# Depthwise convolution: steady-state share of taps seeded by ScalarE and GpSimd reduced from two to one, with VectorE side-task positions moved to match

A Trainium2 kernel in raw Bass, reviewed for correctness before it was run.

## The reference

~~~python
import numpy as np
import jax
import jax.numpy as jnp
def _softmax(x, axis=-1):
    return jax.nn.softmax(x, axis=axis)
def _gelu(x):
    return jax.nn.gelu(x, approximate=True)
def _silu(x):
    return jax.nn.silu(x)
def _sigmoid(x):
    return jax.nn.sigmoid(x)
def _layernorm(x, axis=-1, eps=1e-05):
    m = jnp.mean(x, axis=axis, keepdims=True)
    v = jnp.var(x, axis=axis, keepdims=True)
    return (x - m) / jnp.sqrt(v + eps)
def _scatter_add(tgt, idx, src, axis=0):
    return tgt.at[idx].add(src)
def _segment_sum(src, seg, n):
    return jax.ops.segment_sum(src, seg, n)
kernel_name = 'mk_metaformer_d1_conv_nchw512_r2_c18b30'
def setup_inputs(seed: int=0):
    np.random.seed(seed)
    _w = jnp.asarray
    def _rec_inputs():
        import jax
        import jax.numpy as jnp
        _gk = jax.random.key(seed)
        x = -0.0003929 + 0.9999 * jax.random.normal(jax.random.fold_in(_gk, 1), (8, 256, 32, 32), jnp.float32)
        return x
    x = _rec_inputs()
    def _L0_conv_setup():
        import jax, jax.numpy as jnp
        import numpy as np
        DIM = 8
        EPS_ATT = 1e-15
        BN_EPS = 1e-05
        def conv2d(x, w, groups=1, padding=0):
            return jax.lax.conv_general_dilated(x, w, window_strides=(1, 1), padding=[(padding, padding), (padding, padding)], dimension_numbers=('NCHW', 'OIHW', 'NCHW'), feature_group_count=groups)
        key = jax.random.key(seed)
        ks = jax.random.split(key, 8)
        B, C, H, W = (8, 256, 32, 32)
        TD = 256
        s = lambda k, shape, fan: jax.random.normal(k, shape, jnp.float32) * (1.0 / np.sqrt(fan))
        return {'x': jax.random.normal(ks[0], (B, C, H, W), jnp.float32), 'qkv_w': s(ks[1], (3 * TD, C, 1, 1), C), 'agg_dw_w': s(ks[2], (3 * TD, 1, 5, 5), 25), 'agg_pw_w': s(ks[3], (3 * TD, 3 * TD // (3 * 32), 1, 1), 8), 'proj_w': s(ks[4], (C, 2 * TD, 1, 1), 2 * TD), 'bn_gamma': jnp.ones((C,), jnp.float32), 'bn_beta': jnp.zeros((C,), jnp.float32), 'bn_mean': jax.random.normal(ks[5], (C,), jnp.float32) * 0.1, 'bn_var': jax.random.uniform(ks[6], (C,), jnp.float32, 0.5, 1.5)}
    _L0_conv_all = _L0_conv_setup()
    _L0_conv_in = {k: v for k, v in _L0_conv_all.items() if k in ('qkv_w', 'agg_dw_w', 'agg_pw_w', 'proj_w', 'bn_gamma', 'bn_beta', 'bn_mean', 'bn_var')}
    del _L0_conv_all
    def _L0_ffn_setup():
        import jax, jax.numpy as jnp
        import numpy as np
        N_CONST = 6
        PARTITIONS_OF_6 = [(6,), (5, 1), (4, 2), (4, 1, 1), (3, 3), (3, 2, 1), (3, 1, 1, 1), (2, 2, 2), (2, 2, 1, 1), (2, 1, 1, 1, 1), (1, 1, 1, 1, 1, 1)]
        N_EXPERTS = 6
        TOP_K = 2
        def _partition_weights():
            w = np.zeros((len(PARTITIONS_OF_6), N_EXPERTS), dtype=np.float32)
            for i, partition in enumerate(PARTITIONS_OF_6):
                for j, part in enumerate(partition):
                    if j < N_EXPERTS:
                        w[i, j] = part / N_CONST
            return jnp.asarray(w)
        key = jax.random.key(seed)
        ks = jax.random.split(key, 6)
        B, S, D, F, E, P = (32, 1024, 256, 341, 6, 11)
        scale_in = 1.0 / np.sqrt(D)
        scale_hid = 1.0 / np.sqrt(F)
        return {'x': jax.random.normal(ks[0], (B, S, D), dtype=jnp.float32), 'router_w': jax.random.normal(ks[1], (P, D), dtype=jnp.float32) * scale_in, 'W1': jax.random.normal(ks[2], (E, D, F), dtype=jnp.float32) * scale_in, 'b1': jax.random.normal(ks[3], (E, F), dtype=jnp.float32) * 0.01, 'W2': jax.random.normal(ks[4], (E, F, D), dtype=jnp.float32) * scale_hid, 'b2': jax.random.normal(ks[5], (E, D), dtype=jnp.float32) * 0.01}
    _L0_ffn_all = _L0_ffn_setup()
    _L0_ffn_in = {k: v for k, v in _L0_ffn_all.items() if k in ('router_w', 'W1', 'b1', 'W2', 'b2')}
    del _L0_ffn_all
    return {'x': x, 'L0_conv_qkv_w': _L0_conv_in['qkv_w'], 'L0_conv_agg_dw_w': _L0_conv_in['agg_dw_w'], 'L0_conv_agg_pw_w': _L0_conv_in['agg_pw_w'], 'L0_conv_proj_w': _L0_conv_in['proj_w'], 'L0_conv_bn_gamma': _L0_conv_in['bn_gamma'], 'L0_conv_bn_beta': _L0_conv_in['bn_beta'], 'L0_conv_bn_mean': _L0_conv_in['bn_mean'], 'L0_conv_bn_var': _L0_conv_in['bn_var'], 'L0_ffn_router_w': _L0_ffn_in['router_w'], 'L0_ffn_W1': _L0_ffn_in['W1'], 'L0_ffn_b1': _L0_ffn_in['b1'], 'L0_ffn_W2': _L0_ffn_in['W2'], 'L0_ffn_b2': _L0_ffn_in['b2']}
def reference(x, L0_conv_qkv_w, L0_conv_agg_dw_w, L0_conv_agg_pw_w, L0_conv_proj_w, L0_conv_bn_gamma, L0_conv_bn_beta, L0_conv_bn_mean, L0_conv_bn_var, L0_ffn_router_w, L0_ffn_W1, L0_ffn_b1, L0_ffn_W2, L0_ffn_b2):
    import jax
    import jax.numpy as jnp
    def _L0_conv_ref(x, qkv_w, agg_dw_w, agg_pw_w, proj_w, bn_gamma, bn_beta, bn_mean, bn_var):
        import jax, jax.numpy as jnp
        import numpy as np
        DIM = 8
        EPS_ATT = 1e-15
        BN_EPS = 1e-05
        def conv2d(x, w, groups=1, padding=0):
            return jax.lax.conv_general_dilated(x, w, window_strides=(1, 1), padding=[(padding, padding), (padding, padding)], dimension_numbers=('NCHW', 'OIHW', 'NCHW'), feature_group_count=groups)
        B, _, H, W = x.shape
        qkv = conv2d(x, qkv_w)
        dw_groups = agg_dw_w.shape[0]
        pw_groups = qkv.shape[1] // agg_pw_w.shape[1]
        agg = conv2d(qkv, agg_dw_w, groups=dw_groups, padding=2)
        agg = conv2d(agg, agg_pw_w, groups=pw_groups)
        ms = jnp.concatenate([qkv, agg], axis=1)
        n_h = ms.shape[1] // (3 * DIM)
        t = ms.reshape(B, n_h, 3 * DIM, H * W).transpose(0, 1, 3, 2)
        q = jax.nn.relu(t[..., :DIM])
        k = jax.nn.relu(t[..., DIM:2 * DIM])
        v = t[..., 2 * DIM:]
        v = jnp.concatenate([v, jnp.ones(v.shape[:-1] + (1,), v.dtype)], axis=-1)
        kv = jnp.einsum('bhnd,bhne->bhde', k, v)
        out = jnp.einsum('bhnd,bhde->bhne', q, kv)
        out = out[..., :-1] / (out[..., -1:] + EPS_ATT)
        out = out.transpose(0, 1, 3, 2).reshape(B, n_h * DIM, H, W)
        out = conv2d(out, proj_w)
        inv = jax.lax.rsqrt(bn_var + BN_EPS) * bn_gamma
        out = out * inv[:, None, None] + (bn_beta - bn_mean * inv)[:, None, None]
        return out
    def _L0_ffn_ref(x, router_w, W1, b1, W2, b2):
        import jax, jax.numpy as jnp
        import numpy as np
        N_CONST = 6
        PARTITIONS_OF_6 = [(6,), (5, 1), (4, 2), (4, 1, 1), (3, 3), (3, 2, 1), (3, 1, 1, 1), (2, 2, 2), (2, 2, 1, 1), (2, 1, 1, 1, 1), (1, 1, 1, 1, 1, 1)]
        N_EXPERTS = 6
        TOP_K = 2
        def _partition_weights():
            w = np.zeros((len(PARTITIONS_OF_6), N_EXPERTS), dtype=np.float32)
            for i, partition in enumerate(PARTITIONS_OF_6):
                for j, part in enumerate(partition):
                    if j < N_EXPERTS:
                        w[i, j] = part / N_CONST
            return jnp.asarray(w)
        pw = _partition_weights()
        token_repr = x.mean(axis=1)
        logits = token_repr @ router_w.T
        probs = jax.nn.softmax(logits, axis=-1)
        topk_vals, topk_idx = jax.lax.top_k(probs, TOP_K)
        topk_vals = topk_vals / topk_vals.sum(axis=-1, keepdims=True)
        expert_weights = jnp.einsum('bk,bke->be', topk_vals, pw[topk_idx])
        expert_weights = jnp.where(expert_weights > 1e-06, expert_weights, 0.0)
        h = jax.nn.gelu(jnp.einsum('bsd,edf->ebsf', x, W1) + b1[:, None, None, :], approximate=False)
        out_e = jnp.einsum('ebsf,efd->ebsd', h, W2) + b2[:, None, None, :]
        return jnp.einsum('be,ebsd->bsd', expert_weights, out_e)
    def _gn(v, G=32, eps=1e-05):
        B_, C_, H_, W_ = v.shape
        g = v.reshape(B_, G, C_ // G, H_, W_)
        m = jnp.mean(g, axis=(2, 3, 4), keepdims=True)
        s = jnp.var(g, axis=(2, 3, 4), keepdims=True)
        return ((g - m) / jnp.sqrt(s + eps)).reshape(v.shape)
    def _ln_c(v, eps=1e-06):
        m = jnp.mean(v, axis=1, keepdims=True)
        s = jnp.var(v, axis=1, keepdims=True)
        return (v - m) / jnp.sqrt(s + eps)
    def _ln_t(v, eps=1e-05):
        m = jnp.mean(v, axis=-1, keepdims=True)
        s = jnp.var(v, axis=-1, keepdims=True)
        return (v - m) / jnp.sqrt(s + eps)
    def _to_tokens(v):
        B_, C_, H_, W_ = v.shape
        return v.reshape(B_, C_, H_ * W_).transpose(0, 2, 1)
    def _from_tokens(t, like):
        B_, C_, H_, W_ = like.shape
        return t.transpose(0, 2, 1).reshape(B_, C_, H_, W_)
    x = x + _L0_conv_ref(_ln_c(x), L0_conv_qkv_w, L0_conv_agg_dw_w, L0_conv_agg_pw_w, L0_conv_proj_w, L0_conv_bn_gamma, L0_conv_bn_beta, L0_conv_bn_mean, L0_conv_bn_var)
    t = _to_tokens(x)
    t = t + _L0_ffn_ref(_ln_t(t), L0_ffn_router_w, L0_ffn_W1, L0_ffn_b1, L0_ffn_W2, L0_ffn_b2)
    x = _from_tokens(t, x)
    return x
_drawn_inputs = setup_inputs
def setup_inputs(seed=0):
    import zlib
    import numpy as np
    out = dict(_drawn_inputs(seed))
    spreads = {'L0_conv_bn_gamma': (1.0, 0.6), 'L0_conv_bn_beta': (0.0, 0.1)}
    factors = {'L0_conv_bn_var': 17.264, 'L0_ffn_b1': 8.0, 'L0_ffn_b2': 8.0, 'L0_conv_agg_pw_w': 2.971}
    for name, (base, spread) in spreads.items():
        noise = np.random.default_rng([zlib.crc32(name.encode()), seed]).standard_normal(out[name].shape)
        drawn = base * np.exp(spread * noise) if base else spread * noise
        out[name] = jnp.asarray(drawn.astype(out[name].dtype))
    for name, factor in factors.items():
        out[name] = (out[name] * factor).astype(out[name].dtype)
    return out
~~~

## The kernel before

This version passed the check below.

Parts that the change does not touch are left out, as marked.

~~~python
import numpy as np
from contextlib import ExitStack
import concourse.bass as bass
from concourse import mybir
F32 = mybir.dt.float32
F16 = mybir.dt.float16
U32 = mybir.dt.uint32
ALU = mybir.AluOpType
ACT = mybir.ActivationFunctionType
AX_X = mybir.AxisListType.X
P = 128
B, C, HH, WW = 8, 256, 32, 32
T = HH * WW
CT = C // P
QKV = 3 * C
QT = QKV // P
DIM = 8
TAPS = 5
E, F = 6, 341
FT = (E * F + P - 1) // P
NP_ = 11
CH = 512
NCH = T // CH
TT = T // P
HG = P // DIM
RD = P + HG
WB = 2
GB = 4
LAG = 3
X_SCALE, W_SCALE, G_SCALE = 256.0, 64.0, 16.0
EARLY = 0
LN_C_EPS, LN_T_EPS, ATT_EPS, BN_EPS = 1e-6, 1e-5, 1e-15, 1e-5
CENTER = (TAPS // 2) * TAPS + TAPS // 2
LAST_TAP = CENTER + 1
BASE_TAPS = [CENTER + TAPS, CENTER - TAPS, CENTER - 1, CENTER + 2 * TAPS, CENTER - 2 * TAPS, CENTER - 2,
             CENTER + TAPS + 1, CENTER - TAPS - 1]
def base_taps(first, m):
    return (0 if m < 2 else len(BASE_TAPS)) if first else 2
def tap_order(first, pair):
    skip = BASE_TAPS[:base_taps(first, 2 * pair)] + [CENTER, LAST_TAP]
    return [CENTER] + [t for t in range(TAPS * TAPS) if t not in skip] + [LAST_TAP, None]
def tap_ops(first, pair):
    return sum(2 * len(tap_order(first, p)) for p in range(pair))
def schedule(a, d, c, f):
    o = []
    first_f = EARLY if f and not d and c else 0
    last_f = EARLY if f and d and not a else 0
    features = [(0, n) for n in range(first_f, NCH * FT)] if f else []
    features += [(1, n) for n in range(last_f)]
    todo = list(features)
    def second(k):
        e, n = features[k]
        o.append(("second", n, e))
        if n % FT == FT - 1:
            o.append(("final", n // FT))
    def ffn(k):
        for _ in range(k):
            if todo and (todo[0][0] == 0 or o.count(("exp",))):
                k = len(features) - len(todo)
                e, n = todo.pop(0)
                o.append(("ffn", n, e))
                if k > 0:
                    o.append(("gsplit", features[k - 1][1], features[k - 1][0]))
                if k >= LAG:
                    second(k - LAG)
    def with_base(items):
        for item in items:
            o.append(item)
            o.extend(waiting[:at_a_time])
            del waiting[:at_a_time]
    def qkv(m):
        with_base(("qkv", m, ch) for ch in range(NCH))
    def agg(*ms):
        o.extend(("agg", m, ch) for m in ms for ch in range(NCH))
    first = d and not c
    waiting = [("base", 1, m, i) for m in range(2, QT) for i in range(base_taps(first, m))] if d else []
    at_a_time = 6 if first else 1
    def spread_out(items, every):
        for n, item in enumerate(items):
            o.append(item)
            if n % every == every - 1:
                ffn(1)
    if d:
        qkv(4)
        qkv(5)
    ffn(1)
    if a:
        o.extend([("squares", 0), ("sums", 0)])
    if a and not d:
        o.append(("weights", 0))
    if c:
        agg(4, 5)
        at_a_time = 2
        with_base([("kv", 1, 0), ("kv", 1, 1)])
        at_a_time = 1
        o.append(("mask", 1))
    if a:
        o.append(("stats", 0, 0))
    ffn(1)
    if a:
        o.extend([("stats", 0, 1), ("rnorm", 0)])
    if c:
        spread_out([("att", 1, t) for t in range(TT)], 1)
        o.append(("scale", 1))
    ffn(1)
    if a:
        o.extend([("rbc", 0, ch) for ch in range(NCH)] + [("apply", 0)])
    if a and not d:
        o.append(("weights", 1))
    ffn(1)
    if c:
        o.extend(("back", 1, ch, g) for ch in range(NCH) for g in range(2))
    if a:
        o.extend([("high", 0), ("low", 0)])
    if c:
        with_base(("proj", ch, m) for ch in range(NCH) for m in range(CT))
    if d:
        o.append(("relu_q",))
        spread_out([("tok", t) for t in range(2)], 1)
    if c:
        o.extend([("squares", 1), ("sums", 1)])
    if d:
        spread_out([("tok", t) for t in range(2, TT)], 1)
        with_base([("kv", 0, 0), ("kv", 0, 1)])
        o.append(("mask", 0))
    if c:
        o.extend([("stats", 1, 0), ("rnorm", 1)])
    ffn(1)
    if d:
        spread_out([("att", 0, t) for t in range(TT)], 1)
        o.append(("scale", 0))
    if c:
        o.extend([("rbc", 1, ch) for ch in range(NCH)] + [("apply", 1)])
    ffn(2)
    if d:
        o.extend(("back", 0, ch, g) for ch in range(NCH) for g in range(2))
    if c:
        o.extend([("high", 1), ("low", 1)])
    ffn(1)
    if c:
        o.append(("usum",))
    if a:
        qkv(0)
        qkv(1)
    if c:
        o.append(("logits",))
    ffn(1)
    o.extend(waiting)
    if d:
        agg(0, 1)
    waiting = [("base", 0, m, i) for m in range(2) for i in range(base_taps(not d, m))] if a else []
    ffn(2)
    if a:
        qkv(2)
    if d:
        with_base(("agg", m, ch) for m in (2, 3) for ch in range(NCH))
    o.extend(waiting)
    if c and not a:
        o.append(("exp",))
    ffn(len(todo))
    if f:
        o.append(("gsplit", features[-1][1], features[-1][0]))
        second(len(features) - LAG)
    for ch in range(NCH):
        if a:
            o.append(("qkv", 3, ch))
        if f:
            second(len(features) - LAG + 1 + ch)
    if c and a:
        o.append(("exp",))
    return o
BANKED = ("qkv", "agg", "kv", "stats", "rbc", "att", "back", "proj", "tok", "logits", "ffn")
def fills(order):
    return {it: n for n, it in enumerate([it for it in order if it[0] in BANKED])}
def past(s, k):
    return not isinstance(s, int) or s >= k
def build(nc, x, w_qkv, w_dw, w_pw, w_proj, bn, bn_rows, w_router, w1, b1, w2, b2, parts, out):
    with ExitStack() as ctx:
        def sb(name, shape, dt=F32):
            return ctx.enter_context(nc.sbuf_tensor(name, shape, dt))
        def sem(name):
            return ctx.enter_context(nc.semaphore(name))
        wqh, wql = (sb(n, [P, CT, QKV], F16) for n in ("wqh", "wql"))
        w1h, w1l = (sb(n, [P, CT, FT * P], F16) for n in ("w1h", "w1l"))
        w2h, w2l = (sb(n, [P, FT, C], F16) for n in ("w2h", "w2l"))
        wp = sb("wp", [P, 2 * CT, C])
        pw = sb("pw", [P, QT, P])
        dww = sb("dww", [P, QT, TAPS * TAPS])
        b1s = sb("b1s", [P, FT])
        b2s = sb("b2s", [P, CT, E])
        rws = sb("rws", [P, CT, NP_])
        pws = sb("pws", [P, FT + E, NP_])
        bnc = sb("bnc", [P, 4, CT])
        ident = sb("ident", [P, P])
        blk = sb("blk", [P, P])
        hm = sb("hm", [P, HG])
        mean_w = sb("mean_w", [P, P])
        spread = sb("spread", [P, P])
        iota11 = sb("iota11", [P, NP_])
        pbias = sb("pbias", [P, CT])
        xa = sb("xa", [P, CT, T])
        nrm = sb("nrm", [P, CT, T])
        xh, xl = (sb(n, [P, CT, T], F16) for n in ("xh", "xl"))
        yrs = [sb(f"yr{i}", [P, CT, T]) for i in range(2)]
        ths, tls = ([sb(f"{n}{i}", [P, CT, T], F16) for i in range(2)] for n in ("th", "tl"))
        rb = sb("rb", [P, T])
        qkvs = sb("qkvs", [P, QT, T])
        dwo = sb("dwo", [P, QT, T])
        qr = sb("qr", [P, 2, T])
        kt = sb("kt", [P, TT, 2, P])
        vt = sb("vt", [P, TT, 2, P + 2])
        ac = sb("ac", [P, 2, T])
        kvr = sb("kvr", [P, 2, P + 1])
        kvm = sb("kvm", [P, 2, RD])
        tapb = sb("tapb", [P, 2, T])
        den = sb("den", [P, TT, 2, HG])
        sum_b = sb("sum_b", [P, 2, CH])
        hb = sb("hb", [P, GB, CH])
# ... lines 219 to 239 left out
        dacc = ctx.enter_context(nc.psum_tensor("dacc", [P, 2, T], F32))
        acc = ctx.enter_context(nc.psum_tensor("acc", [P, CT, CH], F32))
        wbk = [ctx.enter_context(nc.psum_tensor(f"wbk{i}", [P, CH], F32)) for i in range(WB)]
# ... lines 243 to 282 left out
        exp_made = sem("exp_made")
        route = sem("route")
        g_high = sem("g_high")
        g_scaled = sem("g_scaled")
# ... lines 287 to 293 left out
        SEED = 4
        NB = CT * NCH
        ROUTE = 13
        block = ctx.enter_context(nc.Block())
        KINDS = [(1, 0, 0, 0), (1, 1, 0, 0), (1, 1, 1, 0), (1, 1, 1, 1), (0, 1, 1, 1), (0, 0, 1, 1), (0, 0, 0, 1)]
        FULL = KINDS[3]
        ORD = {k: schedule(*k) for k in KINDS}
        FIL = {k: fills(o) for k, o in ORD.items()}
        NF = {k: len(f) for k, f in FIL.items()}
        assert all(n % WB == 0 for n in NF.values()) and B % 2 == 0
        def tail(kind, s, it):
            before = FULL if kind == FULL and past(s, 4) else KINDS[KINDS.index(kind) - 1]
            return NF[before] - (FIL[before][it] + 1)
        def is_first(j):
            return isinstance(j, int) and j == 0
        def taps_done(j, pair):
            if is_first(j):
                return tap_ops(True, pair)
            return j * tap_ops(False, QT // 2) + (tap_ops(True, QT // 2) - tap_ops(False, QT // 2)
                                                  + tap_ops(False, pair))
        def base_done(j, m):
            def before(first, m):
                return sum(base_taps(first, i) for i in range(m))
            if is_first(j):
                return before(True, m)
            return j * before(False, QT) + (before(True, QT) - before(False, QT) + before(False, m))
        def drained_qkv(kind, s, base, d, m):
            if d == 1 and m < 4:
                return base - tail(kind, s, ("qkv", m, NCH - 1))
            return base + (FIL[kind]["qkv", m, NCH - 1] + 1)
        def clip(tap):
            dy, dx = tap // TAPS - TAPS // 2, tap % TAPS - TAPS // 2
            oy, iy, ny = max(0, -dy), max(0, dy), HH - abs(dy)
            ox, ix, nx = max(0, -dx), max(0, dx), WW - abs(dx)
            return (slice(oy, oy + ny), slice(ox, ox + nx)), (slice(iy, iy + ny), slice(ix, ix + nx))
        def final_first(kind):
            o = ORD[kind]
            return kind[3] and o.index(("final", 0)) < o.index(("proj", 0, 0))
        def run_steps(eng, step, peeled=4):
            base = 0
# ... lines 334 to 341 left out
            for s in range(peeled + 2 * pairs, B + 3):
                kind = KINDS[max(3, 4 + s - B)]
                step(kind, s, s % 2, base)
                base += NF[kind]
# ... lines 346 to 386 left out
        def _(pe):
# ... lines 388 to 508 left out
            def split_product(dst, wh, wl, dh, dl, m, c):
                parts = [(w, d, k) for w, d in ((wh, dh), (wh, dl), (wl, dh)) for k in range(CT)]
                for i, (w, d, k) in enumerate(parts):
                    last = nc.tensor.matmul(dst, w[:, k, m * P:(m + 1) * P], d[:, k, c * CH:(c + 1) * CH],
                                            start=(i == 0), stop=(i == len(parts) - 1))
                return last
            def second(kind, jf, base, f):
                c, t = f // FT, f % FT
# ... lines 517 to 528 left out
        def _(act):
            act.wait_ge(consts_made, 1)
            act.sem_inc(acc_drained, SEED)
            def step(kind, s, par, base):
# ... lines 533 to 538 left out
                for it in ORD[kind]:
# ... lines 540 to 555 left out
                    if what == "base":
# ... lines 557 to 559 left out
                        x3 = qkvs[:, m, :].rearrange("p (y x) -> p y x", x=WW)
                        w = dww[:, m, BASE_TAPS[i]:BASE_TAPS[i] + 1]
                        if i == 0:
                            act.wait_ge(bank_drained, drained_qkv(kind, s, base, d, m))
                            (oy, ox), (iy, ix) = clip(BASE_TAPS[0])
                            d3 = dwo[:, m, :].rearrange("p (y x) -> p y x", x=WW)
                            ins = nc.scalar.activation(d3[:, oy, :], x3[:, iy, :], ACT.Copy, scale=w)
# ... lines 567 to 572 left out
                    if what == "high":
                        L = it[1]
# ... lines 575 to 579 left out
                    if what == "gsplit":
                        f, e = it[1:]
                        if f == 0:
                            act.wait_ge(route, (jf + e) * ROUTE + ROUTE)
                        act.wait_ge(bank_drained, base + (FIL[kind]["ffn", f, e] + 1))
                        w = ewg[1 - par if e == 0 else par][:, f % FT:f % FT + 1]
                        nc.scalar.activation(gh[:, f % GB, :], hb[:, f % GB, :], ACT.Copy, scale=w).then_inc(g_high, 1)
                        continue
                    if what == "squares":
                        L = it[1]
# ... lines 590 to 693 left out
        def _(pool):
# ... lines 695 to 737 left out
                pool.wait_ge(ln_chain[L], jj * 4 + 3)
                nc.gpsimd.tensor_tensor(sv[L][:, 3, :], sv[L][:, 2, :], mhalf[:], ALU.pow).then_inc(ln_chain[L], 1)
                pool.wait_ge(ln_chain[L], jj * 4 + 4)
                nc.gpsimd.tensor_tensor(rb[:].rearrange("p (t n) -> p t n", n=P),
                                        ident[:].unsqueeze(1).to_broadcast([P, TT, P]),
                                        sv[L][:, 3, :].unsqueeze(2).to_broadcast([P, TT, P]),
                                        ALU.mult).then_inc(diag_made[L], 1)
            def norm_apply(L, src, kind, base):
                pool.wait_ge(bank_drained, base + (FIL[kind]["rbc", L, NCH - 1] + 1))
                for m in range(CT):
                    nc.gpsimd.tensor_tensor(nrm[:, m, :], src[:, m, :], rb[:, :], ALU.mult).then_inc(normed[L], 1)
            def mask_kv(h, kind, base):
                pool.wait_ge(bank_drained, base + (FIL[kind]["kv", h, 1] + 1))
                pool.sem_inc(pool_gate, 1)
                for g in range(2):
                    nc.gpsimd.tensor_tensor(kvm[:, g, 0:P], kvr[:, g, 0:P], blk[:], ALU.mult).then_inc(kvm_made[h], 1)
                    nc.gpsimd.tensor_scalar(kvm[:, g, P:RD], hm[:], kvr[:, g, P:P + 1], 0.0, ALU.mult, ALU.add
                                            ).then_inc(kvm_made[h], 1)
            def scale_att(h, jj):
                for c in range(NCH):
                    pool.wait_ge(rden_made[h], jj * 2 + (c + 1))
                    tl = slice(c * (CH // P), (c + 1) * (CH // P))
                    v = kt[:, tl].rearrange("p t g (h i) -> p (t g h) i", i=DIM)
                    r = den[:, tl].rearrange("p t g h -> p (t g h)").unsqueeze(2).to_broadcast([P, CH // P * 2 * HG, DIM])
                    nc.gpsimd.tensor_tensor(v, v, r, ALU.mult).then_inc(att_scaled[h], 1)
            def lows(L, jj, high, low):
                for m in range(CT):
                    pool.wait_ge(high_made[L], jj * 2 + (m + 1))
                    nc.gpsimd.tensor_tensor(low[:, m, :], nrm[:, m, :], high[:, m, :], ALU.subtract
                                            ).then_inc(low_made[L], 1)
            def step(kind, s, par, base):
                j = s - 2
                jf = s - 3
                for it in ORD[kind]:
                    what = it[0]
                    if what == "sums":
                        norm_sums(it[1], s, (s, j)[it[1]], (xa, yrs[par])[it[1]])
                    elif what == "base":
                        d, m, i = it[1:]
                        done = base_done(s - d, m)
                        pool.wait_ge(tap_scaled, done + (i + 1))
                        d3 = dwo[:, m, :].rearrange("p (y x) -> p y x", x=WW)
                        if i == 0:
                            pool.sem_inc(pool_gate, 1)
                            ins = nc.gpsimd.memset(d3[:, HH - 1:HH, :], 0.0)
                        else:
                            pool.wait_ge(tap_added, done + i)
                            (oy, ox), (iy, ix) = clip(BASE_TAPS[i])
                            t3 = tapb[:, i % 2, :].rearrange("p (y x) -> p y x", x=WW)
                            ins = nc.gpsimd.tensor_tensor(d3[:, oy, ox], d3[:, oy, ox], t3[:, iy, ix], ALU.add)
                        ins.then_inc(tap_added, 1)
                    elif what == "low":
                        L = it[1]
                        lows(L, (s, j)[L], (xh, ths[par])[L], (xl, tls[par])[L])
                    elif what == "rnorm":
                        norm_scale(it[1], (s, j)[it[1]], (LN_C_EPS, LN_T_EPS)[it[1]], kind, base)
                    elif what == "apply":
                        L = it[1]
                        norm_apply(L, (xa, yrs[par])[L], kind, base)
                    elif what == "mask":
                        mask_kv(it[1], kind, base)
                    elif what == "scale":
                        scale_att(it[1], s - 1 - it[1])
                    elif what == "proj":
                        c, m = it[1:]
                        if c == 0 and m == 0:
                            pool.wait_ge(yr_loaded, j * 16 + 16)
                        pool.wait_ge(bank_drained, base + (FIL[kind][it] + 1))
                        v = yrs[par][:, m, c * CH:(c + 1) * CH]
                        nc.gpsimd.tensor_tensor(v, v, sum_b[:, m, :], ALU.add).then_inc(y_made, 1)
                    elif what == "final":
                        c = it[1]
                        for m in range(CT):
                            pool.wait_ge(acc_drained, jf * NB + (SEED + c * CT + m + 1))
                            v = yrs[1 - par][:, m, c * CH:(c + 1) * CH]
                            nc.gpsimd.tensor_tensor(v, v, sum_b[:, m, :], ALU.add).then_inc(out_made, 1)
                    elif what == "gsplit":
                        f, e = it[1:]
                        pool.wait_ge(g_high, (jf + e) * (NCH * FT) + (f + 1))
                        pool.sem_inc(pool_gate, 1)
                        nc.gpsimd.tensor_scalar(hb[:, f % GB, :], hb[:, f % GB, :], ewg[1 - par if e == 0 else par][:, f % FT:f % FT + 1],
                                                0.0, ALU.mult, ALU.add).then_inc(g_scaled, 1)
                        pool.wait_ge(g_scaled, (jf + e) * (NCH * FT) + (f + 1))
                        nc.gpsimd.tensor_tensor(gl[:, f % GB, :], hb[:, f % GB, :], gh[:, f % GB, :], ALU.subtract
                                                ).then_inc(g_low, 1)
            run_steps(pool, step)
        @block.vector
        def _(dve):
            dve.wait_ge(q_means, 1)
            for k in range(CT):
                nc.vector.tensor_tensor(wqr[:, k, 0:CH], wqr[:, k, 0:CH], wbk[0][:], ALU.subtract).then_inc(q_centred, 1)
                nc.vector.tensor_tensor(wqr[:, k, CH:QKV], wqr[:, k, CH:QKV], wbk[1][:, 0:QKV - CH], ALU.subtract
                                        ).then_inc(q_centred, 1)
            dve.wait_ge(bn_loaded, 64)
            nc.vector.tensor_scalar(bnr[:, 1, :], bnr[:, 1, :], BN_EPS, None, ALU.add).then_inc(setup_dve, 1)
            nc.vector.tensor_scalar(bnc[:, 3, :], bnc[:, 3, :], BN_EPS, None, ALU.add).then_inc(setup_dve, 1)
            dve.wait_ge(q_high, 1)
            nc.vector.scalar_tensor_tensor(out=wql[:], in0=wqr, scalar=W_SCALE, in1=wqh[:],
                                           op0=ALU.mult, op1=ALU.subtract).then_inc(q_split, 1)
            dve.wait_ge(w1_means, 1)
            for k in range(CT):
                nc.vector.tensor_tensor(w1r[:, k, :], w1r[:, k, :], dacc[:].rearrange("p a n -> p (a n)"), ALU.subtract
                                        ).then_inc(w1_centred, 1)
                nc.vector.tensor_tensor(rws[:, k, :], rws[:, k, :], acc[:, 0, 0:NP_], ALU.subtract
                                        ).then_inc(w1_centred, 1)
            dve.wait_ge(bn_root, 2)
            nc.vector.reciprocal(bnr[:, 1, :], bnr[:, 1, :]).then_inc(setup_dve, 1)
            nc.vector.reciprocal(bnc[:, 3, :], bnc[:, 3, :]).then_inc(setup_dve, 1)
            dve.wait_ge(setup_dve, 4)
            nc.vector.tensor_tensor(bnr[:, 0, :], bnr[:, 0, :], bnr[:, 1, :], ALU.mult).then_inc(setup_dve, 1)
            nc.vector.tensor_tensor(bnc[:, 0, :], bnc[:, 0, :], bnc[:, 3, :], ALU.mult).then_inc(setup_dve, 1)
            dve.wait_ge(setup_dve, 6)
            nc.vector.tensor_tensor(bnc[:, 2, :], bnc[:, 2, :], bnc[:, 0, :], ALU.mult).then_inc(setup_dve, 1)
            nc.vector.tensor_tensor(wp[:], wp[:], bnr[:, 0, :].unsqueeze(1).to_broadcast([P, 2 * CT, C]), ALU.mult
                                    ).then_inc(setup_dve, 1)
            dve.wait_ge(setup_dve, 7)
            nc.vector.tensor_tensor(pbias[:], bnc[:, 1, :], bnc[:, 2, :], ALU.subtract).then_inc(setup_dve, 1)
            dve.wait_ge(w_high, 1)
            nc.vector.scalar_tensor_tensor(out=w1l[:], in0=w1r, scalar=W_SCALE, in1=w1h[:],
                                           op0=ALU.mult, op1=ALU.subtract).then_inc(setup_dve, 1)
            dve.wait_ge(w_high, 3)
            for i in range(2):
                tl = slice(i * (FT // 2), (i + 1) * (FT // 2))
                nc.vector.scalar_tensor_tensor(out=w2l[:, tl], in0=w2r[i], scalar=W_SCALE, in1=w2h[:, tl],
                                               op0=ALU.mult, op1=ALU.subtract).then_inc(setup_dve, 1)
            dve.wait_ge(consts_made, 1)
            dve.wait_ge(w_loaded, 16 * (4 + HG))
            nc.vector.tensor_tensor(pw[:], pw[:], blk[:].unsqueeze(1).to_broadcast([P, QT, P]), ALU.mult
                                    ).then_inc(setup_dve, 1)
            dve.wait_ge(setup_dve, 13)
            nc.vector.memset(rt[:], 0.0).then_inc(weights_ready, 1)
            def rden_task(h, c, j, par, kind, base):
                dve.wait_ge(bank_drained, base + (FIL[kind]["att", h, (c + 1) * (CH // P) - 1] + 1))
                tl = slice(c * (CH // P), (c + 1) * (CH // P))
                nc.vector.reciprocal(den[:, tl], den[:, tl]).then_inc(rden_made[h], 1)
            def max_task(j, drained):
                dve.wait_ge(bank_drained, drained)
                dve.sem_inc(dve_gate, 1)
                nc.vector.max(mx[:], lg[:]).then_inc(route, 1)
                dve.wait_ge(route, j * ROUTE + 1)
                dve.sem_inc(dve_gate, 1)
                nc.vector.max_index(ix[:], mx[:], lg[:]).then_inc(route, 1)
                nc.vector.tensor_scalar(rt[:, 0:1], mx[:, 0:1], -1.0, None, ALU.mult).then_inc(max_made, 1)
            def route_task(j):
                dve.wait_ge(exp_made, j * 2 + 2)
                nc.vector.reciprocal(rt[:, 4:5], rt[:, 1:2]).then_inc(route, 1)
                dve.wait_ge(route, j * ROUTE + 3)
                nc.vector.tensor_scalar(rt[:, 6:8], rt[:, 2:4], rt[:, 4:5], None, ALU.mult, ALU.add,
                                        accum_out=rt[:, 8:9]).then_inc(route, 1)
                nc.vector.tensor_copy(rt[:, 12:14], ix[:, 0:2]).then_inc(route, 1)
                dve.wait_ge(route, j * ROUTE + 5)
                nc.vector.reciprocal(rt[:, 9:10], rt[:, 8:9]).then_inc(route, 1)
                dve.wait_ge(route, j * ROUTE + 6)
                nc.vector.tensor_scalar(rt[:, 10:12], rt[:, 6:8], rt[:, 9:10], None, ALU.mult).then_inc(route, 1)
                dve.wait_ge(route, j * ROUTE + 7)
                for i in range(2):
                    ins = nc.vector.tensor_scalar(wsel[:, i, :], iota11[:], rt[:, 12 + i:13 + i], rt[:, 10 + i:11 + i],
                                                  ALU.is_equal, ALU.mult)
                ins.then_inc(route, 1)
                dve.wait_ge(route, j * ROUTE + 8)
                nc.vector.tensor_tensor(wsel[:, 0, :], wsel[:, 0, :], wsel[:, 1, :], ALU.add).then_inc(route, 1)
                dve.wait_ge(route, j * ROUTE + 9)
            def ew_task(j, par):
                nc.vector.tensor_tensor(ewt[:], pws[:], wsel[:, 0, :].unsqueeze(1).to_broadcast([P, FT + E, NP_]),
                                        ALU.mult).then_inc(ew_chain, 1)
                dve.wait_ge(ew_chain, j * 2 + 1)
                nc.vector.reduce_sum(ewr[:], ewt[:], axis=AX_X).then_inc(ew_chain, 1)
                dve.wait_ge(ew_chain, j * 2 + 2)
                nc.vector.scalar_tensor_tensor(out=ews[par][:], in0=ewr[:], scalar=1e-6, in1=ewr[:],
                                               op0=ALU.is_gt, op1=ALU.mult).then_inc(route, 1)
                dve.wait_ge(route, j * ROUTE + 10)
                nc.vector.tensor_tensor(obt[:], b2s[:], ews[par][:, FT:FT + E].unsqueeze(1).to_broadcast([P, CT, E]),
                                        ALU.mult).then_inc(route, 1)
                dve.wait_ge(route, j * ROUTE + 11)
                nc.vector.reduce_sum(obs[par][:], obt[:], axis=AX_X).then_inc(route, 1)
                dve.wait_ge(route, j * ROUTE + 12)
                nc.vector.tensor_scalar(ewg[par][:], ews[par][:], G_SCALE, None, ALU.mult).then_inc(route, 1)
            def route_tasks(j, par):
                route_task(j)
                ew_task(j, par)
            DIVIDE = {46: (2, 1, 0), 49: (2, 1, 1), 107: (1, 0, 0), 110: (1, 0, 1)}
            CARRIED = {8: "max", 16: "route"}
            OWN = {134: "max", 142: "route"}
            def small_tasks(n, kind, s, par, base):
                j = s - 2
                if n in DIVIDE and kind[DIVIDE[n][0]]:
                    rden_task(DIVIDE[n][1], DIVIDE[n][2], j, par, kind, base)
                if n in CARRIED and kind[3]:
                    if CARRIED[n] == "max":
                        max_task(j - 1, base - tail(kind, s, ("logits",)))
                    else:
                        route_tasks(j - 1, 1 - par)
                if n in OWN and kind[2] and not kind[0]:
                    if OWN[n] == "max":
                        max_task(j, base + (FIL[kind]["logits",] + 1))
                    else:
                        route_tasks(j, par)
            def step(kind, s, par, base):
                j = s - 2
                if not kind[1]:
                    for n in sorted(list(DIVIDE) + list(OWN)):
                        small_tasks(n, kind, s, par, base)
                    return
                jj = s - 1
                first = is_first(jj)
                d = taps_done(jj, 0)
                n = 0
                for pair in range(QT // 2):
                    for tap in tap_order(first, pair):
                        for m in (2 * pair, 2 * pair + 1):
                            small_tasks(n, kind, s, par, base)
                            a3 = dacc[:, m % 2, :].rearrange("p (y x) -> p y x", x=WW)
                            o3 = dwo[:, m, :].rearrange("p (y x) -> p y x", x=WW)
                            i3 = qkvs[:, m, :].rearrange("p (y x) -> p y x", x=WW)
                            if not first or n > 1:
                                dve.wait_ge(taps, d + (n - 1))
                            if tap is None:
                                ins = nc.vector.tensor_copy(o3[:, :, WW - 1:WW], a3[:, :, WW - 1:WW])
                            elif tap == CENTER:
                                w = dww[:, m, tap:tap + 1]
                                if base_taps(first, m):
                                    dve.wait_ge(tap_added, base_done(jj, m + 1))
                                    ins = nc.vector.scalar_tensor_tensor(out=dacc[:, m % 2, :], in0=qkvs[:, m, :],
                                                                         scalar=w, in1=dwo[:, m, :],
                                                                         op0=ALU.mult, op1=ALU.add)
                                else:
                                    dve.wait_ge(bank_drained, drained_qkv(kind, s, base, 1, m))
                                    ins = nc.vector.tensor_scalar(dacc[:, m % 2, :], qkvs[:, m, :], w, None, ALU.mult)
                            else:
                                (oy, ox), (iy, ix) = clip(tap)
                                dst = o3 if tap == LAST_TAP else a3
                                ins = nc.vector.scalar_tensor_tensor(
                                    out=dst[:, oy, ox], in0=i3[:, iy, ix], scalar=dww[:, m, tap:tap + 1],
                                    in1=a3[:, oy, ox], op0=ALU.mult, op1=ALU.add)
                            ins.then_inc(taps, 1)
                            n += 1
            run_steps(dve, step)
def partition_table():
    partitions = [(6,), (5, 1), (4, 2), (4, 1, 1), (3, 3), (3, 2, 1), (3, 1, 1, 1), (2, 2, 2), (2, 2, 1, 1),
                  (2, 1, 1, 1, 1), (1, 1, 1, 1, 1, 1)]
    w = np.zeros((NP_, E), np.float32)
    for i, part in enumerate(partitions):
        for k, size in enumerate(part):
            w[i, k] = size / 6
    table = np.zeros((P, FT + E, NP_), np.float32)
    for t in range(FT):
        for p in range(P):
            f = t * P + p
            if f < E * F:
                table[p, t] = w[:, f // F]
    table[:, FT:] = w.T[None]
    return table.reshape(P, (FT + E) * NP_)
def kernel(x, L0_conv_qkv_w, L0_conv_agg_dw_w, L0_conv_agg_pw_w, L0_conv_proj_w, L0_conv_bn_gamma, L0_conv_bn_beta,
           L0_conv_bn_mean, L0_conv_bn_var, L0_ffn_router_w, L0_ffn_W1, L0_ffn_b1, L0_ffn_W2, L0_ffn_b2):
    import concourse.bacc as bacc
    from concourse.bass_utils import run_bass_kernel_spmd
    def by_part(a):
        a = np.asarray(a)
        return a.reshape(C // DIM, 3, DIM, -1).transpose(1, 0, 2, 3).reshape(QKV, -1)
    w1 = np.zeros((C, FT * P), np.float32)
    w1[:, :E * F] = np.asarray(L0_ffn_W1).transpose(1, 0, 2).reshape(C, E * F)
    b1 = np.zeros((FT * P,), np.float32)
    b1[:E * F] = np.asarray(L0_ffn_b1).reshape(-1)
    w2 = np.zeros((FT * P, C), np.float32)
    w2[:E * F] = np.asarray(L0_ffn_W2).reshape(E * F, C)
    gamma, beta, mean, var = (np.asarray(a) for a in (L0_conv_bn_gamma, L0_conv_bn_beta, L0_conv_bn_mean,
                                                      L0_conv_bn_var))
    arrays = {
        "x": np.asarray(x).reshape(B, C, T),
        "w_qkv": by_part(L0_conv_qkv_w).T,
        "w_dw": by_part(L0_conv_agg_dw_w),
        "w_pw": by_part(L0_conv_agg_pw_w).T,
        "w_proj": np.asarray(L0_conv_proj_w).reshape(C, 2 * C).T,
        "bn": np.stack([gamma, beta, mean, var]).reshape(4, CT, P).transpose(2, 0, 1),
        "bn_rows": np.stack([gamma, var]),
        "w_router": np.asarray(L0_ffn_router_w).T,
        "w1": w1,
        "b1": b1.reshape(FT, P).T,
        "w2": w2,
        "b2": np.asarray(L0_ffn_b2).T,
        "parts": partition_table(),
    }
    arrays = {n: np.ascontiguousarray(a) for n, a in arrays.items()}
    nc = bacc.Bacc("TRN2", target_bir_lowering=False, num_devices=1, dynamic_dma_scratch_size=1024)
    args = [nc.dram_tensor(n, a.shape, F32, kind="ExternalInput").ap() for n, a in arrays.items()]
    out = nc.dram_tensor("out", (B, C, T), F32, kind="ExternalOutput").ap()
    build(nc, *args, out)
    r = run_bass_kernel_spmd(nc, [arrays], core_ids=[0])
    return np.asarray(r.results[0]["out"]).reshape(B, C, HH, WW)
~~~

## The change

The 5x5 depthwise convolution is split between VectorE, which accumulates most taps in PSUM, and a ScalarE/GpSimd pair that prepares a partial sum in `dwo` beforehand. This version gives that pair one tap instead of two for every item after the first, which removes the `tapb` product and the GpSimd add in the steady state. VectorE then runs 150 tap operations per item instead of 144. The `DIVIDE` and `OWN` positions, where VectorE interleaves reciprocals and routing work, move accordingly.

~~~diff
--- before.py
+++ after.py
@@ -34,9 +34,9 @@
 LAST_TAP = CENTER + 1
 BASE_TAPS = [CENTER + TAPS, CENTER - TAPS, CENTER - 1, CENTER + 2 * TAPS, CENTER - 2 * TAPS, CENTER - 2,
              CENTER + TAPS + 1, CENTER - TAPS - 1]
 def base_taps(first, m):
-    return (0 if m < 2 else len(BASE_TAPS)) if first else 2
+    return (0 if m < 2 else len(BASE_TAPS)) if first else 1
 def tap_order(first, pair):
     skip = BASE_TAPS[:base_taps(first, 2 * pair)] + [CENTER, LAST_TAP]
     return [CENTER] + [t for t in range(TAPS * TAPS) if t not in skip] + [LAST_TAP, None]
 def tap_ops(first, pair):
@@ -914,11 +914,11 @@
                 nc.vector.tensor_scalar(ewg[par][:], ews[par][:], G_SCALE, None, ALU.mult).then_inc(route, 1)
             def route_tasks(j, par):
                 route_task(j)
                 ew_task(j, par)
-            DIVIDE = {46: (2, 1, 0), 49: (2, 1, 1), 107: (1, 0, 0), 110: (1, 0, 1)}
+            DIVIDE = {48: (2, 1, 0), 51: (2, 1, 1), 116: (1, 0, 0), 119: (1, 0, 1)}
             CARRIED = {8: "max", 16: "route"}
-            OWN = {134: "max", 142: "route"}
+            OWN = {140: "max", 148: "route"}
             def small_tasks(n, kind, s, par, base):
                 j = s - 2
                 if n in DIVIDE and kind[DIVIDE[n][0]]:
                     rden_task(DIVIDE[n][1], DIVIDE[n][2], j, par, kind, base)
~~~

## The check

The check is the build for the chip, then a run in the instruction-level simulator with its race detector on. The run must end, and the outputs must be finite and agree with the reference within bounds. The ways it can end:

A. it passes
B. a data race: two accesses to the same memory (SBUF, PSUM or DRAM) that nothing orders, a PSUM bank conflict among them
C. a semaphore race: a wait that different increments can meet, or an increment or clear that is not ordered with a wait and can change what the wait sees
D. deadlock or hang: instructions wait on each other for ever, whether the build finds the cycle, the simulator stops, or the run times out
E. NaN or inf turns up in an output or on the way
F. wrong values: finite, but they differ from the reference by more than the check allows
G. a read of memory that was never written or still holds another tile's data, or an access out of bounds
H. the build refuses the kernel: no space, an operand or instruction that the hardware rules do not allow, or a check of the builder such as low-precision accumulation
I. the chip stops the program with an error

## The review, before the run

**Tap coverage and counts.** A steady pair now has 25 entries in `tap_order`: CENTER, 22 plain taps, LAST_TAP and the `None` copy. That is 50 operations per pair and 150 per item. The first item keeps 52 + 36 + 36 = 124. `tap_ops`, `taps_done` and `base_done` all derive from the same functions, so the `taps` and `tap_added` thresholds follow. Tap 17 is the only seed, and tap 7 returns to the VectorE list. No tap is lost or doubled.

**Seed contents.** ScalarE writes rows 0..30 of `dwo[:, m]`. GpSimd clears row 31 with `memset(d3[:, HH - 1:HH, :], 0.0)`. CENTER waits for `base_done(jj, m + 1)`. Nothing is read unwritten, and `base_taps` stays truthy.

**Side-task positions.** 48, 51, 116, 119, 140 and 148 are all below 150. In the 124-operation first item, 116 and 119 still occur; the others are not needed there. Attention precedes its reciprocals on PE, and `logits` precedes `agg(0, 1)`. No cycle appears here.

**tapb.** The steady state no longer touches it; the first item uses it as before.

**Position of the base items in the schedule.** This deserves the least trust. `waiting` is popped one per item by `with_base` during `qkv(4)` and `qkv(5)`, four items in all.

- Before, the four pops were (2,0), (2,1), (3,0), (3,1). The seeds for m = 4 and 5 came out in `with_base([("kv", 1, 0), ("kv", 1, 1)])`, after `agg(4, 5)`.
- Now `waiting` holds (2,0), (3,0), (4,0), (5,0). All four come out before `agg(4, 5)`.

`agg(4, 5)` in step s belongs to item s-2 and reads the finished `dwo[:, 4]` and `dwo[:, 5]`. `("base", 1, 4, 0)` belongs to item s-1 and overwrites those same rows. `dwo` has a single copy: `sb("dwo", [P, QT, T])`.

The old order was protected by ScalarE's program order. ScalarE appears to drain the work banks: GpSimd cannot access PSUM (the Trainium skill, PSUM page), and VectorE's listed code has no such drain. Having drained `agg(4, ·)`, it knew PE had finished reading. The visible wait in the `i == 0` branch is only `act.wait_ge(bank_drained, drained_qkv(kind, s, base, d, m))`, which covers the qkv source and not the old `dwo` reader.

At s = 2, kind (1,1,1,0), the fills are qkv40, qkv41, qkv50, qkv51, agg40, agg41, and so on, with `WB = 2`.

- agg40 reuses the bank of qkv50, so that bank's drain releases it.
- ScalarE issues base(1,4,0) after that same drain and writes columns 0..991 of `dwo[:, 4]`.
- PE reads columns 0..511 for agg40. Neither access waits for the other.
- GpSimd's row-31 memset waits only on `tap_scaled`, so it is likewise unordered with agg41's read of columns 512..1023.
- Where PE does come later, as in agg50 after base(1,5,0), it reads item 1's seed instead of item 0's result.

VectorE's last writes to `dwo[:, 4]` for the old item may be covered by a wait on the qkv drain, in lines not shown. Such a wait would not cover PE's later read.

If the unshown lines 557 to 559 did wait for agg(4) to drain, ScalarE would be waiting for its own later instruction and the kernel would hang. The complete-looking `i == 0` branch and the old reliance on order make that less likely.

**Other seeds, found safe.**
- m = 2, 3: their agg drains occurred in the previous step.
- m = 0, 1: their seeds are popped during `agg(2, 3)`, after `agg(0, 1)`.
- First item: no `c`, so there is no `agg(4, 5)` of an older item that reads `dwo`.
- `qkvs` reads: qkv(4,1) and qkv(5,1) are drained before the moved seeds.

**Numerics, shapes and space.** Summation order shifts slightly in fp32. No buffer, shape or instruction form is new.

Chances: A 4%, B 79%, C 1%, D 9%, E 0.5%, F 5%, G 0.5%, H 0.5%, I 0.5%.

Forecast: B

## The result

The version failed with a data race.

~~~text
RaceCondition: Single-core race (core 0)
READ(dwo) without proper synchronization with prior op WRITE(dwo) which is Activation instruction #130, but this READ is only synchronized with Activation instructions through #129.
Prior Instruction I-6120 : ACT Activation wait:S[bank_drained]>=60 out=[dt.float32@dwo_set+4096:[[6144, 128], [1, 992]]] in=[dt.float32@qkvs_set+4128:[[6144, 128], [1, 992]], 0, dt.float32@dww_set+117:[[150, 128], [1, 1]], 0] func=ActivationFunctionType.Copy  update:S[tap_scaled]++1
Current Instruction I-588 :  PE Matmult wait:S[taps]>=124 out=[dt.float32@wbk0_set:[[512, 128], [1, 128]]] in=[dt.float32@pw_set+512:[[768, 128], [1, 128]], dt.float32@dwo_set+4096:[[6144, 128], [1, 128]]] start_tensor_calc=True stop_tensor_calc=True tile_size=(128, 128) tile_position=(0, 0) 
~~~

## The repair

A later version passed the same check. Against the failing version:

~~~diff
--- before.py
+++ after.py
@@ -29,19 +29,19 @@
 LAG = 3
 X_SCALE, W_SCALE, G_SCALE = 256.0, 64.0, 16.0
 EARLY = 0
 LN_C_EPS, LN_T_EPS, ATT_EPS, BN_EPS = 1e-6, 1e-5, 1e-15, 1e-5
 CENTER = (TAPS // 2) * TAPS + TAPS // 2
 LAST_TAP = CENTER + 1
 BASE_TAPS = [CENTER + TAPS, CENTER - TAPS, CENTER - 1, CENTER + 2 * TAPS, CENTER - 2 * TAPS, CENTER - 2,
              CENTER + TAPS + 1, CENTER - TAPS - 1]
 def base_taps(first, m):
-    return (0 if m < 2 else len(BASE_TAPS)) if first else 1
+    return (0 if m < 2 else len(BASE_TAPS)) if first else 3
 def tap_order(first, pair):
     skip = BASE_TAPS[:base_taps(first, 2 * pair)] + [CENTER, LAST_TAP]
     return [CENTER] + [t for t in range(TAPS * TAPS) if t not in skip] + [LAST_TAP, None]
 def tap_ops(first, pair):
     return sum(2 * len(tap_order(first, p)) for p in range(pair))
 def schedule(a, d, c, f):
     o = []
     first_f = EARLY if f and not d and c else 0
     last_f = EARLY if f and d and not a else 0
@@ -909,21 +909,21 @@
                 nc.vector.tensor_tensor(obt[:], b2s[:], ews[par][:, FT:FT + E].unsqueeze(1).to_broadcast([P, CT, E]),
                                         ALU.mult).then_inc(route, 1)
                 dve.wait_ge(route, j * ROUTE + 11)
                 nc.vector.reduce_sum(obs[par][:], obt[:], axis=AX_X).then_inc(route, 1)
                 dve.wait_ge(route, j * ROUTE + 12)
                 nc.vector.tensor_scalar(ewg[par][:], ews[par][:], G_SCALE, None, ALU.mult).then_inc(route, 1)
             def route_tasks(j, par):
                 route_task(j)
                 ew_task(j, par)
-            DIVIDE = {48: (2, 1, 0), 51: (2, 1, 1), 116: (1, 0, 0), 119: (1, 0, 1)}
+            DIVIDE = {44: (2, 1, 0), 47: (2, 1, 1), 104: (1, 0, 0), 107: (1, 0, 1)}
             CARRIED = {8: "max", 16: "route"}
-            OWN = {140: "max", 148: "route"}
+            OWN = {128: "max", 136: "route"}
             def small_tasks(n, kind, s, par, base):
                 j = s - 2
                 if n in DIVIDE and kind[DIVIDE[n][0]]:
                     rden_task(DIVIDE[n][1], DIVIDE[n][2], j, par, kind, base)
                 if n in CARRIED and kind[3]:
                     if CARRIED[n] == "max":
                         max_task(j - 1, base - tail(kind, s, ("logits",)))
                     else:
                         route_tasks(j - 1, 1 - par)
~~~

## Which parts matter

Each of these was run through the same check:

- only the part of the repair at lines 38 to 38 (from `return (0 if m < 2 else len(BASE_TAPS)) if first else 1`) of the failing version: deadlocked ("DeadlockException: Deadlock detected! / simulate(): machine quiescent with 23 timeline(s) still parked — deadlock: /   core 0 I-10618: parked on SemWait { wait: SyncWait { sync_type: semaphore, id: 152, ant_name: Some("g_high"), wait_mode: sem_ge_imm, wait_value: Some(192), wait_reg: None }, receive_overhead_ns: 8 }")
- only the part of the repair at lines 918 to 920 (from `DIVIDE = {48: (2, 1, 0), 51: (2, 1, 1), 116: (1, 0, 0), 119: (1, 0, 1)`) of the failing version: failed with a data race, as before

## Why

**The fault.** The change to `base_taps` also moved work across the schedule. `waiting` holds one entry per seed tap for m = 2 to 5. In the steps that have both `d` and `c`, `with_base` pops one entry after each of the four fills in `qkv(4)` and `qkv(5)`.

- With two taps, those pops are (2,0), (2,1), (3,0), (3,1). The seeds of m = 4 and 5 come out at `with_base([("kv", 1, 0), ("kv", 1, 1)])`, after `agg(4, 5)`.
- With one tap, the four pops are (2,0), (3,0), (4,0), (5,0), all before `agg(4, 5)`.

`agg(4, 5)` reads the finished `dwo[:, 4]` and `dwo[:, 5]` of item s-2. The seeds belong to item s-1 and overwrite the same rows. `dwo` has one copy. The seed's visible wait, `drained_qkv(kind, s, base, d, m)`, covers its source `qkvs` only.

**The message, counted out.** Kind (1,0,0,0) makes 12 bank fills and (1,1,0,0) makes 46, so `base` is 58 at s = 2. `("qkv", 4, 1)` is fill 1 there, which gives the printed `bank_drained>=60`. Offset `dwo_set+4096` is m = 4, and `dww_set+117` is 4·25 + 17, the first seed tap. The write is therefore `("base", 1, 4, 0)` for item 1. The PE wait `taps>=124` equals the first item's 52 + 36 + 36, so the read is `agg(4, 0)` of item 0.

That agg is fill 4 of the step, and with `WB = 2` it reuses the bank of fill 2, `qkv(5, 0)`. PE knows ScalarE only through #129, and the seed is #130. This fits #129 being that drain, although the drain code is left out above.

Later reads are worse. If ScalarE drains the banks in listed order, `agg(4, 1)`, `agg(5, 0)` and `agg(5, 1)` reuse banks released only after the relevant ScalarE seed. They would read item 1's seed every time, at least in the rows 0..30 that ScalarE writes.

**The repair.** The line `return (0 if m < 2 else len(BASE_TAPS)) if first else 3` removes the race. `waiting` then holds twelve entries.

- The qkv pops take (2,0), (2,1), (2,2), (3,0).
- The kv pops take (3,1), (3,2), (4,0), (4,1).
- The proj pops take the remaining four.

Every seed of m = 4 and 5 again follows the agg items. This puts the accesses back in a real order, so it does not merely silence the check. It adds no wait: the protection is still list position.

The `DIVIDE` and `OWN` lines do not touch the race, since alone they fail as before. The `OWN` line is needed because three taps leave 23 entries per pair, 46 operations, 138 per item. `OWN` at 140 and 148 is then never reached in kind (0,1,1,1), at s = 8, so item 6 gets no `max_task` or routing there.

On ScalarE in that step, `("exp",)` precedes the last `gsplit`, f = 31 of item 5. `exp` must need `max_task`'s result (its code is left out), so ScalarE would stop there with `g_high` at 191. The waiter needs 5·32 + 32 = 192, the printed value. This matches GpSimd's wait in its own `gsplit`, though the message does not name the engine. The `DIVIDE` keys stay below 138 either way, so the runs do not show that moving them was necessary.

**Not settled.** No run shows the output values of the failing version. Holding the seeds of m = 4 and 5 until after `agg(4, 5)` while keeping one tap was not run.

## On a chip

Yes: ScalarE can overwrite `dwo[:, 4]` before TensorE has read it, and TensorE would then multiply the next item's partial seed, giving wrong outputs. The Trainium skill's architecture page calls unsynchronised access by independent engines a real hazard. The schedule order and the tool's report point to the overwrite, but no chip run is shown.

## The review in hindsight

The review forecast B and named the access pair that the tool reported. The deciding step was counting the pops: "Now `waiting` holds (2,0), (3,0), (4,0), (5,0). All four come out before `agg(4, 5)`." It then checked which item each side belonged to and found that the seed's wait covers only `qkvs`.

The bank arithmetic also fits the message. It said agg40 is released by the drain of qkv50, with the seed issued after that drain, and the tool reports PE synchronised through #129 against a write at #130.

One small gap remains. It named agg50 as the example of a read that comes surely after the seed. By the same bank count, agg41 reuses the bank of qkv51, whose drain follows `("base", 1, 4, 0)`, so its read of m = 4 is also placed after ScalarE's seed. The review listed agg41 only against the GpSimd memset. The letter is unaffected.

## What to carry to other kernels

When a count feeds a queue that is popped at fixed places in a schedule, list the pops again after every change of the count. An item that moves ahead of the reader of a single-copy buffer loses any ordering that only program position gave it. Check too that positions given as operation numbers still lie below the new trip length: the partial repair deadlocked, and its `OWN` keys 140 and 148 lay above a trip of 138.
